# A change to a kernel

A Trainium2 kernel in Tile. Each change is traced through the code before it is run; then its result is given, and at the end why.

## The inputs

From the reference program:

~~~python
kernel_name = 'mk_conv_preact_d4_conv_nchw32_28bf94'
~~~

The reference program's inputs, by name, type and shape:

~~~text
x: float32 [16, 32, 128, 128]
L0_conv_A_a: float32 [128, 128]
L0_conv_A_m: float32 [128, 128]
L0_conv_beta: float32 [3]
L0_conv_W_add: float32 [128, 128]
L0_conv_W_mod: float32 [128, 128]
L0_conv_W1: float32 [128, 256]
L0_conv_b1: float32 [128]
L0_conv_w2: float32 [128]
L0_conv_b2: float32 [1]
L1_conv_offset_conv_w: float32 [18, 32, 3, 3]
L1_conv_offset_conv_b: float32 [18]
L1_conv_gn_offset_w: float32 [18]
L1_conv_gn_offset_b: float32 [18]
L1_conv_in_proj_w: float32 [36, 9]
L1_conv_conv1d_w: float32 [18, 4]
L1_conv_conv1d_b: float32 [18]
L1_conv_x_proj_w: float32 [33, 18]
L1_conv_dt_proj_w: float32 [18, 1]
L1_conv_dt_proj_b: float32 [18]
L1_conv_A_log: float32 [18, 16]
L1_conv_A_b_log: float32 [18, 16]
L1_conv_D_ssm: float32 [18]
L1_conv_out_proj_w: float32 [9, 18]
L1_conv_altho: float32 []
L1_conv_dsc_w: float32 [32, 32, 9, 1]
L1_conv_dsc_b: float32 [32]
L1_conv_gn_w: float32 [32]
L1_conv_gn_b: float32 [32]
L2_conv_weight: float32 [32, 32, 3, 3]
L2_conv_bias: float32 [32]
L3_conv_conv1_w: float32 [32, 160, 3, 3]
L3_conv_conv1_b: float32 [32]
L3_conv_conv2_w: float32 [32, 32, 3, 3]
L3_conv_conv2_b: float32 [32]
L3_conv_conv3_w: float32 [32, 32, 3, 3]
L3_conv_conv3_b: float32 [32]
L3_conv_conv4_w: float32 [32, 32, 3, 3]
L3_conv_conv4_b: float32 [32]
L3_conv_conv5_w: float32 [32, 32, 3, 3]
L3_conv_conv5_b: float32 [32]
L3_conv_conv6_w: float32 [32, 32, 3, 3]
L3_conv_conv6_b: float32 [32]
L3_conv_conv7_w: float32 [32, 32, 3, 3]
L3_conv_conv7_b: float32 [32]
L3_conv_deconv1_w: float32 [32, 32, 2, 2]
L3_conv_deconv1_b: float32 [32]
L3_conv_deconv2_w: float32 [32, 32, 2, 2]
L3_conv_deconv2_b: float32 [32]
L3_conv_deconv3_w: float32 [32, 32, 2, 2]
L3_conv_deconv3_b: float32 [32]
~~~

## The kernel

This version passes the check below. Parts that the changes do not touch are left out, as marked.

~~~python
import math
from contextlib import ExitStack
import numpy as np
import concourse.bass as bass
import concourse.tile as tile
from concourse import mybir
from concourse._compat import with_exitstack
F32 = mybir.dt.float32
AF = mybir.ActivationFunctionType
ALU = mybir.AluOpType
AX = mybir.AxisListType
PSUM = bass.MemoryType.PSUM
DRAM = bass.MemoryType.DRAM
P = 128
B, T, HW = 16, 32, 128
L = HW * HW
NG = B // 4
EPS = 1e-5
K9 = 9
DI = 18
NS = 16
CH = 512
def load(nc, pool, ap, tag):
    t = pool.tile(list(ap.shape), F32, name=tag, tag=tag)
    nc.sync.dma_start(t, ap)
    return t
def rstd_of(nc, pool, var, n, m, tag):
    r = pool.tile([n, m], F32, name=tag, tag=tag)
    nc.vector.tensor_scalar_add(r, var, EPS)
    nc.scalar.activation(r, r, AF.Sqrt)
    nc.vector.reciprocal(r, r)
    return r
def group_stats(nc, pool, psum, mv, avg, n, tag):
    pm = psum.tile([n, 2], F32, name=tag + "_pm", tag="gst")
    nc.tensor.matmul(pm[:, 0:1], avg, mv[:, 0:1], start=True, stop=True)
    mean = pool.tile([n, 1], F32, name=tag + "_m", tag="gs_m")
    nc.vector.tensor_copy(mean, pm[:, 0:1])
    d = pool.tile([n, 1], F32, name=tag + "_d", tag="gs_d")
    nc.vector.tensor_sub(d, mv[:, 0:1], mean)
    nc.vector.tensor_mul(d, d, d)
    nc.vector.tensor_add(d, d, mv[:, 1:2])
    pv = psum.tile([n, 2], F32, name=tag + "_pv", tag="gst")
    nc.tensor.matmul(pv[:, 0:1], avg, d, start=True, stop=True)
    return mean, pv[:, 0:1]
def pair_norm(nc, pool, psum, stats, pairavg, scale, bias, n, tag):
    mv = pool.tile([n, 2], F32, name=tag + "_mv", tag="pn_mv")
    nc.vector.bn_aggr(mv, stats)
    mean, var = group_stats(nc, pool, psum, mv, pairavg, n, tag)
    r = rstd_of(nc, pool, var, n, 1, "pn_r")
    nc.vector.tensor_copy(scale, r)
    nc.vector.tensor_scalar(bias, mean, r, -1.0, ALU.mult, ALU.mult)
def layer0(tc, w, x, x1, nb=B):
    nc = tc.nc
    with ExitStack() as ctx:
        cp = ctx.enter_context(tc.tile_pool(name="l0c", bufs=1))
        xp = ctx.enter_context(tc.tile_pool(name="l0x", bufs=2))
        wp = ctx.enter_context(tc.tile_pool(name="l0w", bufs=2))
        rp = ctx.enter_context(tc.tile_pool(name="l0r", bufs=3))
        sp = ctx.enter_context(tc.tile_pool(name="l0s", bufs=2))
        ps_s = ctx.enter_context(tc.tile_pool(name="l0ps", bufs=2, space=PSUM))
        ps_1 = ctx.enter_context(tc.tile_pool(name="l0p1", bufs=1, space=PSUM))
        xs = {}
        def fetch(b):
            xt = xp.tile([P, T, HW], F32, name="x", tag="x")
            for q in range(4):
                nc.sync.dma_start(
                    xt[:, 8 * q : 8 * q + 8],
                    x[b, 8 * q : 8 * q + 8].rearrange("t c d -> c t d"),
                )
            xs[b] = xt
# ... lines 71 to 81 left out
        zw = cp.tile([P, 63], F32, name="zw", tag="zw")
        nc.vector.memset(zw, 0.0)
        nc.sync.dma_start(zw[:, 31:32], w["w2"])
        nw2 = cp.tile([P, HW], F32, name="nw2", tag="nw2")
        nc.vector.tensor_scalar_mul(nw2, zw[:, 31:32].to_broadcast([P, HW]), -1.0)
        avg = cp.tile([P, P], F32, name="avg", tag="avg")
# ... lines 88 to 90 left out
        bm = cp.tile([P, 1], F32, name="bm", tag="bm")
# ... lines 92 to 100 left out
        def normalise(b):
            xt = xs[b]
            h = xp.tile([P, T, HW], F32, name="h", tag="h")
            sm = sp.tile([P, 16], F32, name="sm", tag="sm")
# ... lines 105 to 109 left out
            pm = ps_1.tile([P, 16], F32, name="pm", tag="tr")
            nc.tensor.matmul(pm, avg, sm, start=True, stop=True)
            nm = sp.tile([P, 16], F32, name="nm", tag="nm")
            nc.scalar.mul(nm, pm, -1.0)
            sq = sp.tile([P, 16], F32, name="sq", tag="sq")
# ... lines 115 to 119 left out
            pv = ps_1.tile([P, 16], F32, name="pv", tag="tr")
# ... lines 121 to 130 left out
        for b in range(nb):
# ... lines 132 to 135 left out
            for tt in range(T // 4):
                t0 = 4 * tt
                ptr = ps_1.tile([P, 4, HW], F32, name="ptr", tag="tr")
                for k in range(4):
                    nc.tensor.transpose(ptr[:, k], h[:, t0 + k], ident)
                hT = wp.tile([P, 4, HW], F32, name="hT", tag="hT")
                nc.scalar.copy(hT, ptr)
                hs = wp.tile([P, 4, HW], F32, name="hs", tag="hs")
# ... lines 144 to 149 left out
                pu = ps_s.tile([P, 4, HW], F32, name="pu", tag="pp")
                nc.tensor.matmul(pu, wu, hs, start=True, stop=True)
                pv = ps_s.tile([P, 4, HW], F32, name="pv", tag="pp")
                nc.tensor.matmul(pv, wv, hs, start=True, stop=True)
                su = wp.tile([P, 4, HW], F32, name="su", tag="su")
                nv = wp.tile([P, 4, HW], F32, name="nv", tag="nv")
# ... lines 156 to 159 left out
                pS = ps_s.tile([P, 4, HW], F32, name="pS", tag="pS")
                for i in range(32):
                    R = rp.tile([P, 4, 4, HW], F32, name="R", tag="R")
# ... lines 163 to 168 left out
                    for q in range(4):
                        nc.tensor.matmul(
                            pS[32 * q : 32 * q + 32], zw[:, 31 - i : 63 - i], R[:, q],
                            start=(i == 0), stop=False,
                            tile_position=(0, 32 * q), skip_group_check=True,
                        )
                for k in range(4):
# ... lines 176 to 178 left out
                G = wp.tile([P, 4, HW], F32, name="G", tag="G")
                nc.scalar.activation(G, pS, AF.Sigmoid, bias=b2)
                nc.vector.tensor_mul(G, G, aa.unsqueeze(1).to_broadcast([P, 4, HW]))
                pa = ps_1.tile([P, 4, HW], F32, name="pa", tag="pam")
                pm = ps_1.tile([P, 4, HW], F32, name="pmm", tag="pz")
                for k in range(4):
                    nc.tensor.matmul(pm[:, k], h[:, t0 + k], am, start=True, stop=True)
                mT = wp.tile([P, 4, HW], F32, name="mT", tag="mT")
# ... lines 187 to 189 left out
                aT = wp.tile([P, 4, HW], F32, name="aT", tag="aT")
                nc.scalar.copy(aT, pa)
                pz = ps_1.tile([P, 4, HW], F32, name="pz", tag="pz")
# ... lines 193 to 195 left out
                o = wp.tile([P, 4, HW], F32, name="o", tag="o")
                nc.vector.scalar_tensor_tensor(
                    o, h[:, t0 : t0 + 4], bet[:, 0:1], xt[:, t0 : t0 + 4], ALU.mult, ALU.add
                )
                nc.vector.tensor_add(o, o, pz)
                r0 = (b % 4) * T + t0
                nc.gpsimd.dma_start(
                    x1[b // 4][r0 : r0 + 4].rearrange("t (c d) -> c t d", d=HW), o
                )
                if tt == 3 and b + 1 < nb:
                    normalise(b + 1)
def clear_border(nc, t, n, m):
    nc.gpsimd.memset(t[:, 0], 0.0)
    nc.gpsimd.memset(t[:, n - 1], 0.0)
    nc.gpsimd.memset(t[:, 1 : n - 1, 0:1], 0.0)
    nc.gpsimd.memset(t[:, 1 : n - 1, m - 1 : m], 0.0)
def load_norm_padded(nc, pool, sp, psum, xg, pairavg, scale, bias, tag):
    hp = pool.tile([P, HW + 2, HW + 2], F32, name=tag, tag=tag)
    clear_border(nc, hp, HW + 2, HW + 2)
    for q in range(8):
        nc.sync.dma_start(
            hp[:, 1 + 16 * q : 17 + 16 * q, 1 : HW + 1],
            xg[:, 2048 * q : 2048 * q + 2048].rearrange("p (r c) -> p r c", c=HW),
        )
    st = sp.tile([P, 32, 6], F32, name=tag + "_st", tag="st32")
    for i in range(32):
        nc.vector.bn_stats(st[:, i], hp[:, 1 + 4 * i : 5 + 4 * i, 1 : HW + 1])
    pair_norm(nc, sp, psum, st, pairavg, scale, bias, P, tag)
    for q in range(4):
        v = hp[:, 1 + 32 * q : 33 + 32 * q, 1 : HW + 1]
        nc.vector.tensor_scalar(v, v, scale, bias, ALU.mult, ALU.add)
    return hp
def conv9(nc, ps, wt, src, r0, nr, nw):
    for t in range(9):
        dy, dx = divmod(t, 3)
        nc.tensor.matmul(
            ps, wt[:, t], src[:, r0 + dy : r0 + dy + nr, dx : dx + nw],
            start=(t == 0), stop=(t == 8),
        )
def layer1_offsets(tc, w, x1, tok, sb1, groups=range(NG)):
    nc = tc.nc
    with ExitStack() as ctx:
        cp = ctx.enter_context(tc.tile_pool(name="ac", bufs=1))
        hpool = ctx.enter_context(tc.tile_pool(name="ah", bufs=2))
        op = ctx.enter_context(tc.tile_pool(name="ao", bufs=1))
        sp = ctx.enter_context(tc.tile_pool(name="as", bufs=2))
        psum = ctx.enter_context(tc.tile_pool(name="ap", bufs=4, space=PSUM))
        psg = ctx.enter_context(tc.tile_pool(name="apg", bufs=2, space=PSUM))
        pairavg = load(nc, cp, w["pairavg"], "pairavg")
        wt = load(nc, cp, w["off_w"], "off_w")
        cols = load(nc, cp, w["off_cols"], "off_cols")
        for g in groups:
            hp = load_norm_padded(
                nc, hpool, sp, psg, x1[g], pairavg, sb1[:, g, 0:1], sb1[:, g, 1:2], "hp"
            )
            off = op.tile([40, L], F32, name="off", tag="off")
            st = sp.tile([40, 32, 6], F32, name="ost", tag="ost")
            for i in range(32):
                ps = psum.tile([40, 512], F32, name="ps", tag="ps")
                conv9(nc, ps, wt, hp, 4 * i, 4, HW)
                nc.scalar.activation(
                    off[:, 512 * i : 512 * i + 512].rearrange("p (h c r) -> p h r c", h=2, r=2),
                    ps.rearrange("p (h r c) -> p h r c", h=2, r=2),
                    AF.Identity, bias=cols[:, 0:1],
                )
                nc.vector.bn_stats(st[:, i], off[:, 512 * i : 512 * i + 512])
            sc = sp.tile([40, 1], F32, name="osc", tag="osc")
            bi = sp.tile([40, 1], F32, name="obi", tag="obi")
            pair_norm(nc, sp, psg, st, pairavg[:40, :40], sc, bi, 40, "on")
            nc.vector.tensor_mul(sc, sc, cols[:, 1:2])
            nc.vector.tensor_scalar(bi, bi, cols[:, 1:2], cols[:, 2:3], ALU.mult, ALU.add)
            for q in range(4):
                v = off[:, 4096 * q : 4096 * q + 4096]
                nc.scalar.activation(v, v, AF.Tanh, bias=bi, scale=sc)
            for b in range(4):
                r = ((4 * g + b) % 8) * K9
                nc.gpsimd.dma_start(tok[(4 * g + b) // 8][r : r + K9], off[10 * b : 10 * b + K9])
def layer1_scan(tc, w, tok, ymap, halves=(0, 1)):
    nc = tc.nc
    NR = 8 * K9
    NCH = L // CH
    with ExitStack() as ctx:
        cp = ctx.enter_context(tc.tile_pool(name="bc", bufs=1))
        wconv = load(nc, cp, w["m_in"], "m_in")
        cw = load(nc, cp, w["m_conv"], "m_conv")
        wc = cp.tile([NR, 2, 4, NR], F32, name="wc", tag="wc")
        for dh in range(2):
            nc.vector.tensor_mul(
                wc[:, dh], cw[:, dh], wconv[:, dh].unsqueeze(1).to_broadcast([NR, 4, NR])
            )
        wdt = load(nc, cp, w["m_x0"], "m_x0")
# ... lines 287 to 289 left out
        wbc = load(nc, cp, w["m_bc"], "m_bc")
        cols = load(nc, cp, w["m_cols"], "m_cols")
        wo = load(nc, cp, w["m_out"], "m_out")
        red = load(nc, cp, w["red"], "red")
# ... lines 294 to 299 left out
        a2 = cp.tile([NR, 1], F32, name="a2", tag="a2")
        nc.scalar.activation(a2, al, AF.Abs)
        nc.scalar.activation(a2, a2, AF.Exp, scale=-1.0)
        nc.vector.tensor_scalar_add(a2, a2, 1.0)
        nc.scalar.activation(a2, a2, AF.Ln)
        nc.vector.scalar_tensor_tensor(a2, al, 0.0, a2, ALU.max, ALU.add)
        nc.vector.tensor_scalar_max(a2, a2, 0.01)
        nc.vector.tensor_scalar_mul(wo, wo, a2)
        yp = ctx.enter_context(tc.tile_pool(name="by", bufs=1))
        for hb in halves:
            yacc = yp.tile([NR, L], F32, name="yacc", tag="yacc")
            with ExitStack() as c2:
                hd = c2.enter_context(tc.tile_pool(name="bh", bufs=2))
                sp = c2.enter_context(tc.tile_pool(name="bs", bufs=3))
                sst = c2.enter_context(tc.tile_pool(name="bst", bufs=2))
                dp = c2.enter_context(tc.tile_pool(name="bd", bufs=3, space=DRAM))
                ps2 = c2.enter_context(tc.tile_pool(name="bp", bufs=3, space=PSUM))
                def head(dr, c):
                    l0 = c * CH
                    yt = hd.tile([NR, CH + 6], F32, name="yt", tag="yt")
# ... lines 320 to 327 left out
                    for dh in range(2):
                        ps = ps2.tile([NR, CH], F32, name="psu", tag="mm")
# ... lines 330 to 334 left out
                        t = hd.tile([NR, CH], F32, name=f"u{dh}", tag=f"u{dh}")
                        nc.scalar.activation(t, ps, AF.Silu, bias=cols[:, dh, 0:1])
                        u.append(t)
                    for dh in range(2):
                        ps = ps2.tile([NR, CH], F32, name="psz", tag="mm")
# ... lines 340 to 342 left out
                        t = hd.tile([NR, CH], F32, name=f"z{dh}", tag=f"z{dh}")
# ... lines 344 to 346 left out
                    for i in range(2):
                        ps = ps2.tile([P, CH], F32, name="psbc", tag="mm")
# ... lines 349 to 352 left out
                        t = hd.tile([P, CH], F32, name=f"bc{i}", tag=f"bc{i}")
                        nc.scalar.copy(t, ps)
                        bc.append(t)
                    for dh in range(2):
                        ps = ps2.tile([NR, CH], F32, name="psdt", tag="mm")
# ... lines 358 to 361 left out
                        e = hd.tile([NR, CH], F32, name="e", tag="e")
                        nc.scalar.activation(e, ps, AF.Abs, bias=cols[:, dh, 1:2])
                        nc.scalar.activation(e, e, AF.Exp, scale=-1.0)
                        r = hd.tile([NR, CH], F32, name="r", tag="r")
# ... lines 366 to 369 left out
                        t = hd.tile([NR, 2, CH], F32, name=f"dt{dh}", tag=f"dt{dh}")
# ... lines 371 to 375 left out
                        m = dp.tile([NR, 2, CH], F32, name=f"dm{dh}", tag=f"dm{dh}")
# ... lines 377 to 379 left out
                for dr in range(2):
                    order = list(range(NCH)) if dr == 0 else list(range(NCH - 1, -1, -1))
                    state = sst.tile([P, DI], F32, name="state", tag="state")
                    nc.vector.memset(state, 0.0)
                    nxt = head(dr, order[0])
                    for n, c in enumerate(order):
                        yt, u, zs, dt, bc = nxt
                        gs = []
                        for dh in range(2):
                            py = ps2.tile([NR, CH], F32, name="py", tag="py")
                            for d9 in range(9):
                                d = 9 * dh + d9
                                dd = sp.tile([P, 2, CH], F32, name="dd", tag="dd", bufs=4)
# ... lines 393 to 395 left out
                                dA = sp.tile([P, CH], F32, name="dA", tag="dA")
# ... lines 397 to 399 left out
                                dB = sp.tile([P, CH], F32, name="dB", tag="dB")
                                nc.vector.tensor_mul(dB, bc[0], dd[:, 1])
                                hh = sp.tile([P, CH], F32, name="hh", tag="hh")
# ... lines 403 to 414 left out
                                hc = sp.tile([P, CH], F32, name="hc", tag="hc")
# ... lines 416 to 421 left out
                            t = hd.tile([NR, CH], F32, name=f"g{dh}", tag=f"g{dh}")
# ... lines 423 to 427 left out
                        po = ps2.tile([NR, CH], F32, name="po", tag="mm")
# ... lines 429 to 440 left out
            with tc.tile_pool(name="byt", bufs=1) as tp:
                yo = tp.tile([NR, HW, HW], F32, name="yo", tag="yo")
# ... lines 443 to 450 left out
def layer1_sample(tc, w, x1, x2, ymap, sb1, batches=range(B)):
    nc = tc.nc
    XB = 8
    HC = 4
    with ExitStack() as ctx:
        cp = ctx.enter_context(tc.tile_pool(name="cc", bufs=1))
        hpool = ctx.enter_context(tc.tile_pool(name="ch", bufs=1))
        fp = ctx.enter_context(tc.tile_pool(name="cf", bufs=4))
        yp = ctx.enter_context(tc.tile_pool(name="cy", bufs=3))
        op = ctx.enter_context(tc.tile_pool(name="co", bufs=1))
        xp = ctx.enter_context(tc.tile_pool(name="cx", bufs=1))
        sp = ctx.enter_context(tc.tile_pool(name="cs", bufs=2))
        psf = ctx.enter_context(tc.tile_pool(name="cpf", bufs=2, space=PSUM))
        pso = ctx.enter_context(tc.tile_pool(name="cpo", bufs=2, space=PSUM))
        psg = ctx.enter_context(tc.tile_pool(name="cpg", bufs=2, space=PSUM))
        dw = load(nc, cp, w["dsc_w"], "dsc_w")
        rows = load(nc, cp, w["dsc_rows"], "dsc_rows")
        ident = load(nc, cp, w["ident"], "ident")
        nrow = load(nc, cp, w["nrow"], "nrow")
        avg = cp.tile([P, P], F32, name="avg", tag="avg")
        nc.vector.memset(avg, 1.0 / P)
        h1, hg = None, None
        for b in batches:
            g, j = divmod(b, 4)
            if g != hg:
                h1, hg = hpool.tile([P, HW, HW], F32, name="h1", tag="h1"), g
# ... lines 477 to 485 left out
            xt = xp.tile([P, T, HW], F32, name="xt", tag="xt")
# ... lines 487 to 489 left out
            ob = op.tile([P, T, HW], F32, name="ob", tag="ob")
            feats = {}
            def features(n):
                ft = fp.tile([P, XB, K9 * T], F32, name="ft", tag="ft")
                for i in range(XB):
                    ps = psf.tile([P, K9 * T], F32, name="psf", tag="psf")
                    nc.tensor.matmul(
                        ps, h1[32 * j : 32 * j + 32, :, n * XB + i], dw[32 * j : 32 * j + 32],
                        start=True, stop=True,
                    )
                    nc.vector.tensor_scalar_mul(ft[:, i], ps, -1.0)
                feats[n] = ft
            po = None
            for n in range(HW // HC):
# ... lines 504 to 507 left out
                yb = yp.tile([P, K9, HC * HW], F32, name="yb", tag="yb")
# ... lines 509 to 514 left out
                if n % 4 == 0:
                    po = pso.tile([P, 4, HW], F32, name="po", tag="po")
# ... lines 517 to 525 left out
                if n % 4 == 3:
                    oc = yp.tile([P, 4, HW], F32, name="oc", tag="oc")
                    nc.scalar.copy(oc, po)
                    pt = pso.tile([P, 4, HC, T], F32, name="pt", tag="pt")
                    for m in range(4):
                        nc.tensor.transpose(
                            pt[:, m].rearrange("p c o -> p (c o)"), oc[:, m], ident
                        )
                    s = slice(c0 + HC - 16, c0 + HC)
                    nc.vector.tensor_add(
                        ob[:, :, s].rearrange("p o (m c) -> p o m c", c=HC),
                        pt.rearrange("p m c o -> p o m c"),
                        rows[:, 0].unsqueeze(2).unsqueeze(3).to_broadcast([P, T, 4, HC]),
                    )
            st = sp.tile([P, 8, 6], F32, name="st", tag="st")
            mv = sp.tile([P, 8, 2], F32, name="mv", tag="mv")
            for og in range(8):
                nc.vector.bn_stats(st[:, og], ob[:, 4 * og : 4 * og + 4])
                nc.vector.bn_aggr(mv[:, og], st[:, og])
            pm = psg.tile([P, 8], F32, name="pm", tag="pg")
            nc.tensor.matmul(pm, avg, mv[:, :, 0], start=True, stop=True)
            mean = sp.tile([P, 8], F32, name="mean", tag="mean")
            nc.vector.tensor_copy(mean, pm)
            d = sp.tile([P, 8], F32, name="d", tag="d")
# ... lines 550 to 552 left out
            pv = psg.tile([P, 8], F32, name="pv", tag="pg")
            nc.tensor.matmul(pv, avg, d, start=True, stop=True)
            r = rstd_of(nc, sp, pv, P, 8, "r8")
            sc = sp.tile([P, 8, 4], F32, name="sc", tag="sc")
            nc.vector.tensor_mul(
                sc, rows[:, 1].rearrange("p (a b) -> p a b", b=4),
                r.unsqueeze(2).to_broadcast([P, 8, 4]),
            )
            bi = sp.tile([P, 8, 4], F32, name="bi", tag="bi")
            nc.vector.tensor_mul(bi, sc, mean.unsqueeze(2).to_broadcast([P, 8, 4]))
            nc.vector.tensor_sub(bi, rows[:, 2].rearrange("p (a b) -> p a b", b=4), bi)
            scf = sc.rearrange("p a b -> p (a b)").unsqueeze(2).to_broadcast([P, T, HW])
            bif = bi.rearrange("p a b -> p (a b)").unsqueeze(2).to_broadcast([P, T, HW])
            nc.vector.tensor_add(xt, xt, bif)
            nc.vector.tensor_mul(ob, ob, scf)
            nc.vector.tensor_add(ob, ob, xt)
            nc.gpsimd.dma_start(
                x2[g][T * j : T * j + T].rearrange("o (r c) -> r o c", c=HW), ob
            )
def layer2(tc, w, x2, x3, sb3, groups=range(NG)):
    nc = tc.nc
    with ExitStack() as ctx:
        cp = ctx.enter_context(tc.tile_pool(name="dc", bufs=1))
        hpool = ctx.enter_context(tc.tile_pool(name="dh", bufs=2))
        xp = ctx.enter_context(tc.tile_pool(name="dx", bufs=2))
        sp = ctx.enter_context(tc.tile_pool(name="dsp", bufs=2))
        psum = ctx.enter_context(tc.tile_pool(name="dp", bufs=4, space=PSUM))
        psg = ctx.enter_context(tc.tile_pool(name="dpg", bufs=2, space=PSUM))
        pairavg = load(nc, cp, w["pairavg"], "pairavg")
        wt = load(nc, cp, w["l2_w"], "l2_w")
        bcol = load(nc, cp, w["l2_b"], "l2_b")
        for g in groups:
            sc = sp.tile([P, 1], F32, name="sc", tag="sc")
            bi = sp.tile([P, 1], F32, name="bi", tag="bi")
            hp = load_norm_padded(nc, hpool, sp, psg, x2[g], pairavg, sc, bi, "hp")
            st = sp.tile([P, 32, 6], F32, name="st3", tag="st3")
            for q in range(8):
                xs = xp.tile([P, 2048], F32, name="xs", tag="xs")
                nc.sync.dma_start(xs, x2[g][:, 2048 * q : 2048 * q + 2048])
                xo = xp.tile([P, 2048], F32, name="xo", tag="xo")
                for i in range(4):
                    ps = psum.tile([P, 512], F32, name="ps", tag="ps")
                    conv9(nc, ps, wt, hp, 16 * q + 4 * i, 4, HW)
                    v = slice(512 * i, 512 * i + 512)
                    nc.vector.scalar_tensor_tensor(
                        xo[:, v], ps, bcol, xs[:, v], ALU.add, ALU.add
                    )
                    nc.vector.bn_stats(st[:, 4 * q + i], xo[:, v])
                nc.scalar.dma_start(x3[g][:, 2048 * q : 2048 * q + 2048], xo)
            pair_norm(nc, sp, psg, st, pairavg, sb3[:, g, 0:1], sb3[:, g, 1:2], P, "n3")
def layer3_edges(tc, w, x3, p1, sb3, batches=range(B)):
    nc = tc.nc
    with ExitStack() as ctx:
        cp = ctx.enter_context(tc.tile_pool(name="ec", bufs=1))
        ap = ctx.enter_context(tc.tile_pool(name="ea", bufs=2))
        fp = ctx.enter_context(tc.tile_pool(name="ef", bufs=1))
        op = ctx.enter_context(tc.tile_pool(name="eo", bufs=2))
        sp = ctx.enter_context(tc.tile_pool(name="es", bufs=2))
        psum = ctx.enter_context(tc.tile_pool(name="ep", bufs=4, space=PSUM))
        psg = ctx.enter_context(tc.tile_pool(name="epg", bufs=2, space=PSUM))
        wt = load(nc, cp, w["c1_w"], "c1_w")
        bcol = load(nc, cp, w["c1_b"], "c1_b")
        selq = load(nc, cp, w["selq"], "selq")
        avg = cp.tile([P, P], F32, name="avg", tag="avg")
        nc.vector.memset(avg, 1.0 / P)
        cb = cp.tile([P, NG, 4, 2], F32, name="cb", tag="cb")
        for q in range(4):
            pq = psg.tile([P, NG, 2], F32, name="pq", tag="pg")
            nc.tensor.matmul(pq, selq[:, q], sb3, start=True, stop=True)
            nc.vector.tensor_copy(cb[:, :, q], pq)
        W1 = HW + 2
        for b in batches:
            g, j = divmod(b, 4)
            a = ap.tile([P, 36, W1], F32, name="a", tag="a")
            xg = x3[g][T * j : T * j + T].rearrange("c (r w) -> c r w", w=HW)
            nc.gpsimd.memset(a[0:32, 0:2, 1 : HW + 1], 0.0)
            nc.gpsimd.memset(a[96:128, 34:36, 1 : HW + 1], 0.0)
            for q in range(4):
                lo, hi = max(0, 32 * q - 2), min(HW, 32 * q + 34)
                o = lo - (32 * q - 2)
                nc.sync.dma_start(
                    a[32 * q : 32 * q + 32, o : o + hi - lo, 1 : HW + 1], xg[:, lo:hi]
                )
            v = a[:, :, 1 : HW + 1]
            nc.vector.tensor_scalar(v, v, cb[:, g, j, 0:1], cb[:, g, j, 1:2], ALU.mult, ALU.add)
            nc.scalar.copy(a[0:32, 1, 1 : HW + 1], a[0:32, 3, 1 : HW + 1])
            nc.scalar.copy(a[96:128, 34, 1 : HW + 1], a[96:128, 32, 1 : HW + 1])
            nc.scalar.copy(a[:, :, 0:1], a[:, :, 2:3])
            nc.scalar.copy(a[:, :, HW + 1 : HW + 2], a[:, :, HW - 1 : HW])
            def s(dy, dx):
                return a[:, 1 + dy : 35 + dy, 1 + dx : 1 + dx + HW]
            f = []
            for i in range(5):
                t = fp.tile([P, 34, W1], F32, name=f"f{i}", tag=f"f{i}")
# ... lines 647 to 650 left out
            V = nc.vector
# ... lines 652 to 667 left out
            mv = sp.tile([P, 5, 2], F32, name="mv", tag="mv")
            for i in range(5):
                st = sp.tile([P, 8, 6], F32, name="st", tag="st")
# ... lines 671 to 673 left out
            pm = psg.tile([P, 5], F32, name="pm", tag="pg")
            nc.tensor.matmul(pm, avg, mv[:, :, 0], start=True, stop=True)
            mean = sp.tile([P, 5], F32, name="mean", tag="mean")
            V.tensor_copy(mean, pm)
            d = sp.tile([P, 5], F32, name="d", tag="d")
# ... lines 679 to 681 left out
            pv = psg.tile([P, 5], F32, name="pv", tag="pg")
            nc.tensor.matmul(pv, avg, d, start=True, stop=True)
            r = sp.tile([P, 5], F32, name="r", tag="r")
# ... lines 685 to 694 left out
            pl = op.tile([P, 16, 64], F32, name="pl", tag="pl")
            for n in range(8):
                ps = psum.tile([P, 4, HW], F32, name="ps", tag="ps")
# ... lines 698 to 713 left out
def layer3_net(tc, w, x3, p1, out, sb3, groups=range(NG)):
    nc = tc.nc
    with ExitStack() as ctx:
        cp = ctx.enter_context(tc.tile_pool(name="fc", bufs=1))
        ap = ctx.enter_context(tc.tile_pool(name="fa", bufs=1))
        bp = ctx.enter_context(tc.tile_pool(name="fb", bufs=1))
        xp = ctx.enter_context(tc.tile_pool(name="fx", bufs=2))
        psum = ctx.enter_context(tc.tile_pool(name="fp", bufs=6, space=PSUM))
# ... lines 722 to 724 left out
        def conv_pool(i, src, n, dst):
            nr = 512 // n
            for q in range(n // nr):
                ps = psum.tile([P, nr, n], F32, name="ps", tag="ps")
                conv9(nc, ps, wc[i], src, nr * q, nr, n)
                m = bp.tile([P, nr // 2, n // 2], F32, name="m", tag="m", bufs=3)
# ... lines 731 to 738 left out
        def conv(i, src, n, dst):
            nr = min(n, 512 // n)
            for q in range(n // nr):
                ps = psum.tile([P, nr, n], F32, name="ps", tag="ps")
                conv9(nc, ps, wc[i], src, nr * q, nr, n)
                nc.scalar.activation(
                    dst[:, nr * q : nr * q + nr], ps, AF.Identity, bias=bb[:, i - 2 : i - 1]
                )
        def deconv(i, src, n, dst):
            nr = min(n, 512 // n)
            for q in range(n // nr):
                for pq in range(4):
                    a, c = divmod(pq, 2)
                    ps = psum.tile([P, nr, n], F32, name="ps", tag="ps")
# ... lines 753 to 761 left out
        def padded(pool, n, tag, bufs=1):
            t = pool.tile([P, n + 2, n + 2], F32, name=tag, tag=tag, bufs=bufs)
            clear_border(nc, t, n + 2, n + 2)
            return t
        for g in groups:
# ... lines 767 to 772 left out
            d1 = bp.tile([P, 16, 16], F32, name="d1", tag="d1")
# ... lines 774 to 776 left out
            d2 = bp.tile([P, 32, 32], F32, name="d2", tag="d2")
# ... lines 778 to 780 left out
            d3 = bp.tile([P, 64, 64], F32, name="d3", tag="d3")
# ... lines 782 to 784 left out
            for q in range(16):
                xs = xp.tile([P, 1024], F32, name="xs", tag="xs")
                nc.sync.dma_start(xs, x3[g][:, 1024 * q : 1024 * q + 1024])
                xn = xp.tile([P, 1024], F32, name="xn", tag="xn")
# ... lines 789 to 791 left out
                for i in range(2):
                    ps = psum.tile([P, 512], F32, name="ps", tag="ps")
# ... lines 794 to 806 left out
def network(ctx, tc, w, x, out):
    nc = tc.nc
    dram = ctx.enter_context(tc.tile_pool(name="scratch", bufs=1, space=DRAM))
    def scratch(shape, tag):
        return dram.tile(shape, F32, name=tag, tag=tag)
    x1 = [scratch([P, L], f"x1_{g}") for g in range(NG)]
    x2 = [scratch([P, L], f"x2_{g}") for g in range(NG)]
    x3 = [scratch([P, L], f"x3_{g}") for g in range(NG)]
    tok = [scratch([8 * K9, L], f"tok_{h}") for h in range(2)]
    ymap = [scratch([8 * K9, HW, HW], f"ymap_{h}") for h in range(2)]
    p1 = [scratch([P, 64, 64], f"p1_{g}") for g in range(NG)]
    keep = ctx.enter_context(tc.tile_pool(name="keep", bufs=1))
    sb1 = keep.tile([P, NG, 2], F32, name="sb1", tag="sb1")
    sb3 = keep.tile([P, NG, 2], F32, name="sb3", tag="sb3")
    layer0(tc, w, x, x1)
    layer1_offsets(tc, w, x1, tok, sb1)
    layer1_scan(tc, w, tok, ymap)
    layer1_sample(tc, w, x1, x2, ymap, sb1)
    layer2(tc, w, x2, x3, sb3)
    layer3_edges(tc, w, x3, p1, sb3)
    layer3_net(tc, w, x3, p1, out, sb3)
def _diag(a, n):
    i, o = a.shape[0], a.shape[-1]
    r = np.zeros((n * i,) + a.shape[1:-1] + (n * o,), a.dtype)
    for k in range(n):
        r[k * i : (k + 1) * i, ..., k * o : (k + 1) * o] = a
    return r
def _col(a, n):
    return np.tile(a, n)[:, None]
def pack(inp):
    f = np.float32
    w = {}
    i = {k.split("_", 2)[2]: v for k, v in inp.items() if k.startswith("L0_")}
    w["ident"] = np.eye(P, dtype=f)
    w["wu"] = i["W1"][:, :P].T
    w["wv"] = i["W1"][:, P:].T
    w["b1"] = i["b1"][:, None]
    w["b2"] = _col(i["b2"], P)
    w["w2"] = i["w2"][:, None]
    w["aa"] = i["A_a"].T
    w["am"] = i["A_m"].T
    w["wadd"] = i["W_add"].T
    w["wmod"] = i["W_mod"].T
    w["beta"] = np.tile(i["beta"], (P, 1))
    i = {k.split("_", 2)[2]: v for k, v in inp.items() if k.startswith("L1_")}
    w["pairavg"] = np.kron(np.eye(P // 2, dtype=f), np.full((2, 2), 0.5, f))
    ow = i["offset_conv_w"][:10].reshape(10, T, 9).transpose(1, 2, 0)
    w["off_w"] = _diag(ow, 4)
    w["off_cols"] = np.concatenate(
        [_col(i[k][:10], 4) for k in ("offset_conv_b", "gn_offset_w", "gn_offset_b")], 1
    )
    iw = i["in_proj_w"].reshape(4, 9, K9).transpose(2, 0, 1)
    w["m_in"] = _diag(iw, 8)
    cw = i["conv1d_w"].reshape(2, 9, 4).transpose(0, 2, 1)
    w["m_conv"] = np.tile(np.tile(cw, (1, 1, 8))[None], (72, 1, 1, 1))
    xw = i["x_proj_w"]
    x0 = np.broadcast_to(xw[0].reshape(2, 9).T[:, :, None, None], (9, 2, 2, 9))
    w["m_x0"] = _diag(x0, 8)
    w["m_dtw"] = np.tile(np.tile(i["dt_proj_w"].reshape(2, 9), (1, 8))[None], (72, 1, 1))
    bc = xw[1:].reshape(2, NS, 2, 9).transpose(3, 2, 0, 1)
    w["m_bc"] = _diag(bc, 8)
    w["m_cols"] = np.stack(
        [np.tile(i[k].reshape(2, 9), (1, 8)).T for k in ("conv1d_b", "dt_proj_b", "D_ssm")], 2
    )
    w["m_out"] = _diag(i["out_proj_w"].reshape(K9, 2, 9).transpose(2, 1, 0), 8)
    w["m_a"] = np.tile(np.stack([i["A_log"].T, i["A_b_log"].T], 1), (8, 1, 1))
    w["altho"] = np.tile(np.reshape(i["altho"], (1, 1)), (72, 1))
    red = np.zeros((NS, 9, 9), f)
    for d in range(9):
        red[:, d, d] = 1.0
    w["red"] = _diag(red, 8)
    cum = np.zeros((K9, K9), f)
    for k in range(K9):
        for m in range(min(k, 5), max(k, 3) + 1):
            if k != 4:
                cum[m, k] = 1.0
    w["cum"] = _diag(cum, 8)
    pat = 2 * np.arange(2)[:, None, None] + np.arange(2)[None, None, :] + np.zeros((1, HW, 1))
    w["rowpat"] = np.tile(pat.reshape(1, CH).astype(f), (72, 1))
    w["dsc_w"] = np.tile(i["dsc_w"][..., 0].transpose(1, 2, 0).reshape(T, K9 * T), (4, 1))
    w["dsc_rows"] = np.tile(np.stack([i["dsc_b"], i["gn_w"], i["gn_b"]])[None], (P, 1, 1))
    w["nrow"] = -np.arange(P, dtype=f)[:, None]
    def conv(a):
        return _diag(a.reshape(a.shape[0], a.shape[1], 9).transpose(1, 2, 0), 4)
    w["l2_w"] = conv(inp["L2_conv_weight"])
    w["l2_b"] = _col(inp["L2_conv_bias"], 4)
    i = {k.split("_", 2)[2]: v for k, v in inp.items() if k.startswith("L3_")}
    w["c1_w"] = np.stack([conv(i["conv1_w"][:, T * n : T * n + T]) for n in range(5)], 1)
    w["c1_b"] = _col(i["conv1_b"], 4)
    selq = np.zeros((4, T, 4, 4, T), f)
    for q in range(4):
        for c in range(T):
            selq[q, c, q, :, c] = 1.0
    w["selq"] = selq.reshape(P, 4, P)
    for n in range(2, 8):
        w[f"c{n}_w"] = conv(i[f"conv{n}_w"])
    for n in range(1, 4):
        w[f"d{n}_w"] = _diag(i[f"deconv{n}_w"].reshape(T, T, 4).transpose(0, 2, 1), 4)
    w["l3_b"] = np.concatenate(
        [_col(i[f"conv{n}_b"], 4) for n in range(2, 8)]
        + [_col(i[f"deconv{n}_b"], 4) for n in range(1, 4)], 1,
    )
    return {k: np.ascontiguousarray(v) for k, v in w.items()}
def kernel(**inputs):
    import concourse.bacc as bacc
    from concourse.bass_utils import run_bass_kernel_spmd
    inputs = {k: np.asarray(v) for k, v in inputs.items()}
    nc = bacc.Bacc("TRN2", target_bir_lowering=False, num_devices=1)
    arrays, aps = {}, {}
    for name, a in {"x": inputs["x"], **pack(inputs)}.items():
        arrays[f"in_{name}"] = np.ascontiguousarray(a)
        aps[name] = nc.dram_tensor(
            f"in_{name}", a.shape, mybir.dt.from_np(a.dtype), kind="ExternalInput"
        ).ap()
    out = nc.dram_tensor("out_0", (B, T, HW, HW), F32, kind="ExternalOutput").ap()
    with tile.TileContext(nc) as tc:
        network(tc, aps, aps["x"], out)
    r = run_bass_kernel_spmd(nc, [arrays], core_ids=[0])
    return r.results[0]["out_0"]
~~~

## The check

Each version is built for the chip and then run in the instruction-level simulator with its race detector on. The run must end, and the outputs must be finite and agree with the reference within bounds. A version can fail by a data race, a semaphore race, a deadlock, NaN or inf, wrong values, a read of memory that it has not written, or a refusal by the build. The simulator fills memory that was never written with NaN and refuses most reads of bytes that still belong to an earlier tile. Tile gives a tile its slot at its first write; tiles of one tag take their slots in the order in which the code first writes them, while other ready work may be reordered; a deadlock over slots is found when the kernel is built.

## Change 1, to the kernel above

~~~diff
--- before.py
+++ after.py
@@ -209,22 +209,6 @@
     nc.gpsimd.memset(t[:, n - 1], 0.0)
     nc.gpsimd.memset(t[:, 1 : n - 1, 0:1], 0.0)
     nc.gpsimd.memset(t[:, 1 : n - 1, m - 1 : m], 0.0)
-def load_norm_padded(nc, pool, sp, psum, xg, pairavg, scale, bias, tag):
-    hp = pool.tile([P, HW + 2, HW + 2], F32, name=tag, tag=tag)
-    clear_border(nc, hp, HW + 2, HW + 2)
-    for q in range(8):
-        nc.sync.dma_start(
-            hp[:, 1 + 16 * q : 17 + 16 * q, 1 : HW + 1],
-            xg[:, 2048 * q : 2048 * q + 2048].rearrange("p (r c) -> p r c", c=HW),
-        )
-    st = sp.tile([P, 32, 6], F32, name=tag + "_st", tag="st32")
-    for i in range(32):
-        nc.vector.bn_stats(st[:, i], hp[:, 1 + 4 * i : 5 + 4 * i, 1 : HW + 1])
-    pair_norm(nc, sp, psum, st, pairavg, scale, bias, P, tag)
-    for q in range(4):
-        v = hp[:, 1 + 32 * q : 33 + 32 * q, 1 : HW + 1]
-        nc.vector.tensor_scalar(v, v, scale, bias, ALU.mult, ALU.add)
-    return hp
 def conv9(nc, ps, wt, src, r0, nr, nw):
     for t in range(9):
         dy, dx = divmod(t, 3)
@@ -232,36 +216,79 @@
             ps, wt[:, t], src[:, r0 + dy : r0 + dy + nr, dx : dx + nw],
             start=(t == 0), stop=(t == 8),
         )
+def load_windows(nc, pool, xg, j, tag):
+    t = pool.tile([P, HW // 2, HW + 2], F32, name=tag, tag=tag)
+    n = HW // 2
+    nc.gpsimd.memset(t[:, :, 0:1], 0.0)
+    nc.gpsimd.memset(t[:, :, HW + 1 : HW + 2], 0.0)
+    nc.gpsimd.memset(t[0:32, 0, :], 0.0)
+    nc.gpsimd.memset(t[96:128, n - 1, :], 0.0)
+    rows = xg[T * j : T * j + T].rearrange("c (r w) -> c r w", w=HW)
+    for s in range(4):
+        lo, hi = (1, n) if s == 0 else (0, n - 1) if s == 3 else (0, n)
+        a = 2 * lo + s - 1
+        nc.sync.dma_start(
+            t[32 * s : 32 * s + 32, lo:hi, 1 : HW + 1], rows[:, a : a + 2 * (hi - lo) - 1 : 2]
+        )
+    return t
+def norm_windows(nc, sp, psum, t, avg, tag):
+    n = HW // 2
+    st = sp.tile([P, 16, 6], F32, name=tag + "_st", tag="st16")
+    for i in range(16):
+        nc.vector.bn_stats(st[:, i], t[:, 4 * i : 4 * i + 4, 1 : HW + 1])
+    sb = sp.tile([P, 2], F32, name=tag + "_sb", tag="nw_sb")
+    pair_norm(nc, sp, psum, st, avg, sb[:, 0:1], sb[:, 1:2], P, tag)
+    for q in range(2):
+        v = t[:, 32 * q : 32 * q + 32, 1 : HW + 1]
+        nc.vector.tensor_scalar(v, v, sb[:, 0:1], sb[:, 1:2], ALU.mult, ALU.add)
+    nc.gpsimd.memset(t[0:32, 0, :], 0.0)
+    nc.gpsimd.memset(t[96:128, n - 1, :], 0.0)
+    return sb
 def layer1_offsets(tc, w, x1, tok, sb1, groups=range(NG)):
     nc = tc.nc
     with ExitStack() as ctx:
         cp = ctx.enter_context(tc.tile_pool(name="ac", bufs=1))
-        hpool = ctx.enter_context(tc.tile_pool(name="ah", bufs=2))
+        hpool = ctx.enter_context(tc.tile_pool(name="ah", bufs=4))
         op = ctx.enter_context(tc.tile_pool(name="ao", bufs=1))
         sp = ctx.enter_context(tc.tile_pool(name="as", bufs=2))
         psum = ctx.enter_context(tc.tile_pool(name="ap", bufs=4, space=PSUM))
         psg = ctx.enter_context(tc.tile_pool(name="apg", bufs=2, space=PSUM))
-        pairavg = load(nc, cp, w["pairavg"], "pairavg")
-        wt = load(nc, cp, w["off_w"], "off_w")
+        avgw = load(nc, cp, w["avgw"], "avgw")
+        avgo = load(nc, cp, w["avgo"], "avgo")
+        selw = load(nc, cp, w["selw"], "selw")
+        wt = load(nc, cp, w["off_ww"], "off_ww")
         cols = load(nc, cp, w["off_cols"], "off_cols")
         for g in groups:
-            hp = load_norm_padded(
-                nc, hpool, sp, psg, x1[g], pairavg, sb1[:, g, 0:1], sb1[:, g, 1:2], "hp"
-            )
-            off = op.tile([40, L], F32, name="off", tag="off")
-            st = sp.tile([40, 32, 6], F32, name="ost", tag="ost")
-            for i in range(32):
-                ps = psum.tile([40, 512], F32, name="ps", tag="ps")
-                conv9(nc, ps, wt, hp, 4 * i, 4, HW)
-                nc.scalar.activation(
-                    off[:, 512 * i : 512 * i + 512].rearrange("p (h c r) -> p h r c", h=2, r=2),
-                    ps.rearrange("p (h r c) -> p h r c", h=2, r=2),
-                    AF.Identity, bias=cols[:, 0:1],
-                )
-                nc.vector.bn_stats(st[:, i], off[:, 512 * i : 512 * i + 512])
-            sc = sp.tile([40, 1], F32, name="osc", tag="osc")
-            bi = sp.tile([40, 1], F32, name="obi", tag="obi")
-            pair_norm(nc, sp, psg, st, pairavg[:40, :40], sc, bi, 40, "on")
+            hw = []
+            pc = psg.tile([P, 2], F32, name="pc", tag="pc", bufs=1)
+            for j in range(4):
+                t = load_windows(nc, hpool, x1[g], j, "hw")
+                sb = norm_windows(nc, sp, psg, t, avgw, f"w{j}")
+                nc.tensor.matmul(pc, selw[:, j], sb, start=(j == 0), stop=(j == 3))
+                hw.append(t)
+            nc.vector.tensor_copy(sb1[:, g], pc)
+            off = op.tile([P, L], F32, name="off", tag="off")
+            st = sp.tile([P, 32, 6], F32, name="ost", tag="ost")
+            for i in range(16):
+                o = off[:, 1024 * i : 1024 * i + 1024]
+                ov = o.rearrange("p (h c r) -> p h c r", h=4, r=2)
+                for r in range(2):
+                    ps = psum.tile([P, 4, HW], F32, name="ps", tag="ps")
+                    for dx in range(3):
+                        for j in range(4):
+                            nc.tensor.matmul(
+                                ps[32 * j : 32 * j + 32], wt[:, r, dx],
+                                hw[j][:, 4 * i : 4 * i + 4, dx : dx + HW],
+                                start=(dx == 0), stop=(dx == 2), tile_position=(0, 32 * j),
+                            )
+                    nc.scalar.activation(
+                        ov[:, :, :, r], ps, AF.Identity, bias=cols[:, 0:1]
+                    )
+                for q in range(2):
+                    nc.vector.bn_stats(st[:, 2 * i + q], o[:, 512 * q : 512 * q + 512])
+            sc = sp.tile([P, 1], F32, name="osc", tag="osc")
+            bi = sp.tile([P, 1], F32, name="obi", tag="obi")
+            pair_norm(nc, sp, psg, st, avgo, sc, bi, P, "on")
             nc.vector.tensor_mul(sc, sc, cols[:, 1:2])
             nc.vector.tensor_scalar(bi, bi, cols[:, 1:2], cols[:, 2:3], ALU.mult, ALU.add)
             for q in range(4):
@@ -269,7 +296,7 @@
                 nc.scalar.activation(v, v, AF.Tanh, bias=bi, scale=sc)
             for b in range(4):
                 r = ((4 * g + b) % 8) * K9
-                nc.gpsimd.dma_start(tok[(4 * g + b) // 8][r : r + K9], off[10 * b : 10 * b + K9])
+                nc.gpsimd.dma_start(tok[(4 * g + b) // 8][r : r + K9], off[32 * b : 32 * b + K9])
 def layer1_scan(tc, w, tok, ymap, halves=(0, 1)):
     nc = tc.nc
     NR = 8 * K9
@@ -573,33 +600,65 @@
     nc = tc.nc
     with ExitStack() as ctx:
         cp = ctx.enter_context(tc.tile_pool(name="dc", bufs=1))
-        hpool = ctx.enter_context(tc.tile_pool(name="dh", bufs=2))
+        hpool = ctx.enter_context(tc.tile_pool(name="dh", bufs=4))
         xp = ctx.enter_context(tc.tile_pool(name="dx", bufs=2))
         sp = ctx.enter_context(tc.tile_pool(name="dsp", bufs=2))
         psum = ctx.enter_context(tc.tile_pool(name="dp", bufs=4, space=PSUM))
         psg = ctx.enter_context(tc.tile_pool(name="dpg", bufs=2, space=PSUM))
-        pairavg = load(nc, cp, w["pairavg"], "pairavg")
-        wt = load(nc, cp, w["l2_w"], "l2_w")
+        avgw = load(nc, cp, w["avgw"], "avgw")
+        avg2 = load(nc, cp, w["avg2"], "avg2")
+        sel2 = load(nc, cp, w["sel2"], "sel2")
+        wt = load(nc, cp, w["l2_ww"], "l2_ww")
         bcol = load(nc, cp, w["l2_b"], "l2_b")
         for g in groups:
-            sc = sp.tile([P, 1], F32, name="sc", tag="sc")
-            bi = sp.tile([P, 1], F32, name="bi", tag="bi")
-            hp = load_norm_padded(nc, hpool, sp, psg, x2[g], pairavg, sc, bi, "hp")
-            st = sp.tile([P, 32, 6], F32, name="st3", tag="st3")
-            for q in range(8):
-                xs = xp.tile([P, 2048], F32, name="xs", tag="xs")
-                nc.sync.dma_start(xs, x2[g][:, 2048 * q : 2048 * q + 2048])
-                xo = xp.tile([P, 2048], F32, name="xo", tag="xo")
-                for i in range(4):
-                    ps = psum.tile([P, 512], F32, name="ps", tag="ps")
-                    conv9(nc, ps, wt, hp, 16 * q + 4 * i, 4, HW)
-                    v = slice(512 * i, 512 * i + 512)
-                    nc.vector.scalar_tensor_tensor(
-                        xo[:, v], ps, bcol, xs[:, v], ALU.add, ALU.add
-                    )
-                    nc.vector.bn_stats(st[:, 4 * q + i], xo[:, v])
-                nc.scalar.dma_start(x3[g][:, 2048 * q : 2048 * q + 2048], xo)
-            pair_norm(nc, sp, psg, st, pairavg, sb3[:, g, 0:1], sb3[:, g, 1:2], P, "n3")
+            pc = psg.tile([P, 2], F32, name="pc", tag="pc", bufs=1)
+            for pr in range(2):
+                hw = []
+                for j in range(2):
+                    t = load_windows(nc, hpool, x2[g], 2 * pr + j, "hw")
+                    norm_windows(nc, sp, psg, t, avgw, f"w{j}")
+                    hw.append(t)
+                xv = [
+                    a[64 * pr : 64 * pr + 64].rearrange("c (h r w) -> c r h w", r=2, w=HW)
+                    for a in (x2[g], x3[g])
+                ]
+                st = sp.tile([P, 16, 6], F32, name="st3", tag="st3")
+                for q in range(4):
+                    xs = xp.tile([P, 16, HW], F32, name="xs", tag="xs")
+                    for j in range(2):
+                        for r in range(2):
+                            p0 = 64 * j + 32 * r
+                            nc.sync.dma_start(
+                                xs[p0 : p0 + 32],
+                                xv[0][32 * j : 32 * j + 32, r, 16 * q : 16 * q + 16],
+                            )
+                    xo = xp.tile([P, 16, HW], F32, name="xo", tag="xo")
+                    for i in range(4):
+                        ps = psum.tile([P, 4, HW], F32, name="ps", tag="ps")
+                        r0 = 16 * q + 4 * i
+                        for dx in range(3):
+                            for j in range(2):
+                                nc.tensor.matmul(
+                                    ps[64 * j : 64 * j + 64], wt[:, dx],
+                                    hw[j][:, r0 : r0 + 4, dx : dx + HW],
+                                    start=(dx == 0), stop=(dx == 2), tile_position=(0, 64 * j),
+                                )
+                        v = xo[:, 4 * i : 4 * i + 4]
+                        nc.vector.scalar_tensor_tensor(
+                            v, ps, bcol, xs[:, 4 * i : 4 * i + 4], ALU.add, ALU.add
+                        )
+                        nc.vector.bn_stats(st[:, 4 * q + i], v)
+                    for j in range(2):
+                        for r in range(2):
+                            p0 = 64 * j + 32 * r
+                            nc.scalar.dma_start(
+                                xv[1][32 * j : 32 * j + 32, r, 16 * q : 16 * q + 16],
+                                xo[p0 : p0 + 32],
+                            )
+                sb = sp.tile([P, 2], F32, name="sb", tag="sb")
+                pair_norm(nc, sp, psg, st, avg2, sb[:, 0:1], sb[:, 1:2], P, "n3")
+                nc.tensor.matmul(pc, sel2[:, pr], sb, start=(pr == 0), stop=(pr == 1))
+            nc.vector.tensor_copy(sb3[:, g], pc)
 def layer3_edges(tc, w, x3, p1, sb3, batches=range(B)):
     nc = tc.nc
     with ExitStack() as ctx:
@@ -849,12 +908,6 @@
     w["wmod"] = i["W_mod"].T
     w["beta"] = np.tile(i["beta"], (P, 1))
     i = {k.split("_", 2)[2]: v for k, v in inp.items() if k.startswith("L1_")}
-    w["pairavg"] = np.kron(np.eye(P // 2, dtype=f), np.full((2, 2), 0.5, f))
-    ow = i["offset_conv_w"][:10].reshape(10, T, 9).transpose(1, 2, 0)
-    w["off_w"] = _diag(ow, 4)
-    w["off_cols"] = np.concatenate(
-        [_col(i[k][:10], 4) for k in ("offset_conv_b", "gn_offset_w", "gn_offset_b")], 1
-    )
     iw = i["in_proj_w"].reshape(4, 9, K9).transpose(2, 0, 1)
     w["m_in"] = _diag(iw, 8)
     cw = i["conv1d_w"].reshape(2, 9, 4).transpose(0, 2, 1)
@@ -888,7 +941,40 @@
     w["nrow"] = -np.arange(P, dtype=f)[:, None]
     def conv(a):
         return _diag(a.reshape(a.shape[0], a.shape[1], 9).transpose(1, 2, 0), 4)
-    w["l2_w"] = conv(inp["L2_conv_weight"])
+    eye2 = np.kron(np.eye(T // 2, dtype=f), np.ones((2, 2), f))
+    mid = np.zeros((4, T, 4, T), f)
+    mid[1:3] = (0.25 * eye2)[None, :, None, :]
+    w["avgw"] = mid.reshape(P, P)
+    selw = np.zeros((4, T, 4, 4, T), f)
+    for j in range(4):
+        selw[1, :, j, j] = np.eye(T, dtype=f)
+    w["selw"] = selw.reshape(P, 4, P)
+    avgo = np.zeros((4, 32, 4, 32), f)
+    for j in range(4):
+        avgo[j, :10, j, :10] = np.kron(np.eye(5, dtype=f), np.full((2, 2), 0.5, f))
+        avgo[j, 10:, j, 10:] = np.eye(22, dtype=f)
+    w["avgo"] = avgo.reshape(P, P)
+    avg2 = np.zeros((2, 2, T, 2, 2, T), f)
+    for j in range(2):
+        avg2[j, :, :, j] = (0.25 * eye2)[None, :, None, :]
+    w["avg2"] = avg2.reshape(P, P)
+    sel2 = np.zeros((2, 2, T, 2, 4, T), f)
+    for pr in range(2):
+        for j in range(2):
+            sel2[j, 0, :, pr, 2 * pr + j] = np.eye(T, dtype=f)
+    w["sel2"] = sel2.reshape(P, 2, P)
+    def window(a):
+        r = np.zeros((4, a.shape[1], 2, 3, a.shape[0]), f)
+        for row in range(2):
+            r[row : row + 3, :, row] = a.transpose(2, 1, 3, 0)
+        return r.reshape(4 * a.shape[1], 2, 3, a.shape[0])
+    ow = window(inp["L1_conv_offset_conv_w"][:10])
+    w["off_ww"] = np.pad(ow, ((0, 0), (0, 0), (0, 0), (0, 22)))
+    oc = np.zeros((4, 32, 3), f)
+    for n, k in enumerate(("offset_conv_b", "gn_offset_w", "gn_offset_b")):
+        oc[:, :10, n] = inp["L1_conv_" + k][:10]
+    w["off_cols"] = oc.reshape(P, 3)
+    w["l2_ww"] = window(inp["L2_conv_weight"]).transpose(0, 2, 1, 3).reshape(P, 3, 2 * T)
     w["l2_b"] = _col(inp["L2_conv_bias"], 4)
     i = {k.split("_", 2)[2]: v for k, v in inp.items() if k.startswith("L3_")}
     w["c1_w"] = np.stack([conv(i["conv1_w"][:, T * n : T * n + T]) for n in range(5)], 1)
~~~

### Trace

1. Hunks in order.
- Removes `load_norm_padded`.
- Adds `load_windows` (tile [128,64,130], four row-shifted partition groups, strided DMAs) and `norm_windows` (tags st16, nw_sb).
- `layer1_offsets`: hpool bufs 4; new weights avgw, avgo, selw, off_ww; PSUM tag pc; off becomes [128,L]; column-tiled matmuls into ps [128,4,128].
- tok store reads `off[32*b : 32*b+K9]`.
- `layer2`: batches in pairs, 64-wide column tiles, new xs/xo layout, avg2, sel2, pc.
- `pack`: drops pairavg, off_w, l2_w; adds the new arrays.

2. Dropped names. As weight keys, `pairavg`, `off_w` and `l2_w` are read only in the two rewritten functions in the printed code. `inp["L1_conv_offset_conv_w"]`: the old key `offset_conv_w` came from `k.split("_", 2)[2]` of an L1_ key, so the full name is L1_<word>_offset_conv_w. The L2 keys are `L2_conv_weight`, which suggests the word "conv".

3. `load_windows` indices, n=64. Group s, slot h should hold image row 2h+s-1.
- s=0: lo=1, hi=64, a=1; slice 1:126:2 gives rows 1..125, 63 rows; h=1 holds row 1.
- s=1: a=0; 0:127:2 gives rows 0..126, 64 rows.
- s=2: a=1; 1:128:2 gives rows 1..127, 64 rows.
- s=3: lo=0, hi=63, a=2; 2:127:2 gives rows 2..126, 63 rows; h=63 would be row 128.
The two missing slots are covered by `memset(t[0:32, 0, :])` and `memset(t[96:128, n-1, :])`, and columns 0 and 129 by the first two memsets. Every byte of t has a writer. The memsets overlap at the corners; Tile tracks them as writes to one tile.

4. Input statistics. bn_stats covers 16 chunks of 4×128 per partition. Groups 0 and 3 include a zero row, but `mid[1:3]` weights only source groups 1 and 2 (even and odd rows, all 128 together). With matmul as lhsT.T @ rhs, dim 0 of avgw is the source. Each output averages 2 groups × 2 channels at 0.25. In `group_stats`, `d = (mv0 - mean)^2 + var` uses the broadcast mean on all partitions and again draws only from groups 1 and 2. Counts are equal (8192 each), so the result is the pair-group variance. The normalisation turns the pad rows into `bias`; the two trailing memsets zero them again, and the `1 : HW + 1` slice leaves pad columns alone.

5. sb1 assembly. `selw[1, :, j, j] = eye` takes source group 1, channel c, to output partition 32j+c. Four matmuls accumulate into pc with start only at j=0, and rows outside block j add zero. Could the gst matmuls with `start=True` between them clear pc's bits? The Trainium skill, PSUM — Partial Sum Buffer, states that a first matmul clears the bits of its own bank only. pc has its own tag and live tiles take separate banks, so its bits survive. The layout 32j+c matches x1's row `(b % 4) * T + t`.

6. PSUM count. ap: ps 2 KiB × 4 = 4 banks. apg: gst × 2, pc × 1. Total 7 of 8. layer2 comes to the same 7.

7. SBUF in `layer1_offsets`, bytes per partition: hw 64×130×4 = 33280, ×4 = 133120; off 65536; sum 198656. Constants: avgw 512, avgo 512, selw 2048, off_ww 2×3×32×4 = 768, cols 32 padded: 3872. sp, two bufs each: st16 768, ost 1536, eight small tags (nw_sb, pn_mv, gs_m, gs_d, pn_r, osc, obi, with margin) about 512. keep 64. Total about 205400, against about 212992 usable. The old version held 2×67600 + 65536 + 4608 + 512 = 205856 before its small tiles, so the new sum is no larger. layer2: 133120 + xs/xo 4×8192 = 165888 plus small items.

8. Slots. Four hw tiles of group g are live until the last convolution; the g+1 tiles take slots released when those matmuls end, and the matmuls need nothing from g+1. pc of g is released by the copy to sb1. nw_sb of j is read by the pc matmul straight away. In layer2, pr=0 holds two hw slots and pr=1 the other two; pc stays open across both pairs while gst rotates through its own two slots. No cycle forms.

9. Offset convolution. `window`: `a.transpose(2,1,3,0)` is (dy, ci, dx, co), placed at s = row+dy. Output row 2h+row at tap dy needs image row 2h+row+dy-1 = 2h+s-1, matching step 3. lhsT `wt[:, r, dx]` is [128,32], rhs [128,4,128] = 512 columns. Four groups are open in one bank, each starting at dx=0. The same PSUM page states the cleared region is the bank times the quadrants written, and groups in different quadrants are independent; j writes quadrant j only. All four use row position 0, so the row-tile collision does not arise. `tile_position=(0, 32*j)` equals the output start partition. layer0's similar matmuls pass `skip_group_check=True`; these do not. There the group is left open with `stop=False` for a later matmul in lines that are left out, whereas here each group has one output slice with start and stop. What the group check demands, the Trainium skill does not say.

10. off layout. Old chunk i of 512 held rows 4i+2h+r in order (h c r), so a row pair H sits at 256H with index 2c+r. New: chunk 1024i holds pairs 4i..4i+3, `ov[:, :, :, r]` has offset 256h+2c+r. For i=15, h=3: pair 63 at 16128. Identical. Both r are written before `bn_stats` reads the two halves; st indices reach 31.

11. Padded channels 10..31: weights and bias are zero, so off=0, variance 0, rstd = 1/sqrt(1e-5), finite. sc and bi are multiplied by zero columns, giving tanh(0). avgo pairs channels 0..9 within each block. The store reads partitions 32b..32b+8, channels 0..8 as before.

12. layer2 convolution. l2_ww is (P, dx, row, co) reshaped to 64 columns, so output partition is 64j+32r+co, which is `p0`. Groups cover quadrants 0–1 and 2–3, disjoint. `bcol` tiles the bias four times, indexed by co. xv is "c r h w"; `[32j:32j+32, r, 16q:16q+16]` gives rows 2h+r for h in 16q..16q+15, and ps covers h = r0..r0+3 into xo rows 4i..4i+3. For q=3, i=3: h=60..63. x3 is written whole over pr, j, r, q; the stores name disjoint bytes.

13. sb3. avg2 averages over r and the channel pair inside batch j at 0.25, equal counts of 8192. `sel2[j, 0, :, pr, 2*pr+j]` maps partition 64j+c to 32(2pr+j)+c, the layout `selq` expects. Two matmuls accumulate, then one copy. The uses of sb1 in `layer1_sample` and of sb3 in `layer3_net` are left out; the layouts they see are unchanged.

14. Weighing. Indices, weights, statistics, space and slots all close. The riskiest new access is the interleaved accumulation into one ps bank, closed on the hardware side by the disjoint slices `ps[32 * j : 32 * j + 32]` and `ps[64 * j : 64 * j + 64]`. What remains is a possible refusal of the interleaved groups; it does not follow from a printed line. The forecast is a pass.

Verdict before the run: it passes the check (chance of passing: 66 in 100).

### Result

The version passed the check. It also gave the right result on a Trainium2 chip.

## Why change 1 passed

A near version read memory that it had not written, or went out of bounds:

~~~text
RuntimeError: Attempt to read data for psum tensor ps_33837 (id: 938) accessed memory that's potentially conflicting with
  - pu_33356 (line 150, id: 923)
~~~

From that version to this one:

~~~diff
--- before.py
+++ after.py
@@ -247,5 +247,4 @@
 def layer1_offsets(tc, w, x1, tok, sb1, groups=range(NG)):
     nc = tc.nc
-    NO = 3 * 32 + 10
     with ExitStack() as ctx:
         cp = ctx.enter_context(tc.tile_pool(name="ac", bufs=1))
@@ -271,5 +270,4 @@
             off = op.tile([P, L], F32, name="off", tag="off")
             st = sp.tile([P, 32, 6], F32, name="ost", tag="ost")
-            nc.vector.memset(st, 0.0)
             for i in range(16):
                 o = off[:, 1024 * i : 1024 * i + 1024]
@@ -280,13 +278,13 @@
                         for j in range(4):
                             nc.tensor.matmul(
-                                ps[32 * j : 32 * j + 10], wt[:, r, dx],
+                                ps[32 * j : 32 * j + 32], wt[:, r, dx],
                                 hw[j][:, 4 * i : 4 * i + 4, dx : dx + HW],
                                 start=(dx == 0), stop=(dx == 2), tile_position=(0, 32 * j),
                             )
                     nc.scalar.activation(
-                        ov[:NO, :, :, r], ps[:NO], AF.Identity, bias=cols[:NO, 0:1]
+                        ov[:, :, :, r], ps, AF.Identity, bias=cols[:, 0:1]
                     )
                 for q in range(2):
-                    nc.vector.bn_stats(st[:NO, 2 * i + q], o[:NO, 512 * q : 512 * q + 512])
+                    nc.vector.bn_stats(st[:, 2 * i + q], o[:, 512 * q : 512 * q + 512])
             sc = sp.tile([P, 1], F32, name="osc", tag="osc")
             bi = sp.tile([P, 1], F32, name="obi", tag="obi")
@@ -295,6 +293,6 @@
             nc.vector.tensor_scalar(bi, bi, cols[:, 1:2], cols[:, 2:3], ALU.mult, ALU.add)
             for q in range(4):
-                v = off[:NO, 4096 * q : 4096 * q + 4096]
-                nc.scalar.activation(v, v, AF.Tanh, bias=bi[:NO], scale=sc[:NO])
+                v = off[:, 4096 * q : 4096 * q + 4096]
+                nc.scalar.activation(v, v, AF.Tanh, bias=bi, scale=sc)
             for b in range(4):
                 r = ((4 * g + b) % 8) * K9
@@ -971,5 +969,6 @@
             r[row : row + 3, :, row] = a.transpose(2, 1, 3, 0)
         return r.reshape(4 * a.shape[1], 2, 3, a.shape[0])
-    w["off_ww"] = window(inp["L1_conv_offset_conv_w"][:10])
+    ow = window(inp["L1_conv_offset_conv_w"][:10])
+    w["off_ww"] = np.pad(ow, ((0, 0), (0, 0), (0, 0), (0, 22)))
     oc = np.zeros((4, 32, 3), f)
     for n, k in enumerate(("offset_conv_b", "gn_offset_w", "gn_offset_b")):
~~~

The exposed place is the evacuation in `layer1_offsets`: one `nc.scalar.activation` reads `ps` over all four quadrants, while each batch has only 10 real offset channels. It holds because `np.pad(ow, ((0, 0), (0, 0), (0, 0), (0, 22)))` widens `wt[:, r, dx]` to 32 columns and the matmuls write `ps[32 * j : 32 * j + 32]`. All 128 partitions thus have a writer, and the padded ones hold zeros.

The near version wrote `ps[32 * j : 32 * j + 10]` and read `ps[:NO]` with `NO = 3 * 32 + 10`, which is 106. Partitions 10..31, 42..63 and 74..95, 66 in all, had no writer. The message names `ps_33837` against `pu_33356`, the `pu` tile of `layer0`; it does not name the reader, which is likely that activation.

The deciding rule comes from the check and the message: the simulator refuses most reads of bytes that still belong to an earlier tile, the near version's read of `ps` among them. The Trainium skill, PSUM — Partial Sum Buffer, agrees that a matmul leaves the data on the inactive partitions of a quadrant untouched. The original kernel packed 40 channels densely into `ps` of `[40, 512]`, so it had no gaps. The near version on a chip: not run.

The trace in hindsight. The forecast was right. Steps 9 and 11 decided it (32-column weights, zero padding), but neither asked whether every partition of `ps` has a writer, and step 14 ranked interleaved groups as the main risk.

Step 7 is false twice. "4608 + 512 = 205856": `off_w` is 9×40×4 = 1440 bytes, giving 202688; with st32 and ost (1536 each) the old total passes 205760, so the new 205408 is still smaller. "eight small tags": seven are listed.

Step 2 guessed the L1 key name; step 9's reading of `skip_group_check` and step 13's consumers rested on left-out lines. The pass settles the acceptance of interleaved groups and the space.

To carry over. When column-tiled matmuls write partition slices of one PSUM tile and a single instruction then reads across the slices, list the partitions written against the partitions read and confirm that no gap lies between them.
